# A change to a kernel

A Trainium2 kernel in raw Bass. Each change is traced through the code before it is run; then its result is given, and at the end why.

## The inputs

From the reference program:

~~~python
kernel_name = 'mk_hybrid_d4_jaxref_r8_e2a317'
~~~

The reference program's inputs, by name, type and shape:

~~~text
L0_attn_a_x: float32 [4, 512, 128]
L0_attn_a_rms1_w: float32 [128]
L0_attn_a_rms2_w: float32 [128]
L0_attn_a_in_proj_w: float32 [512, 128]
L0_attn_a_conv_w: float32 [256, 4]
L0_attn_a_conv_b: float32 [256]
L0_attn_a_x_proj_w: float32 [40, 256]
L0_attn_a_dt_proj_w: float32 [256, 8]
L0_attn_a_dt_proj_b: float32 [256]
L0_attn_a_A_log: float32 [256, 16]
L0_attn_a_D_skip: float32 [256]
L0_attn_a_out_proj_w: float32 [128, 256]
L0_attn_a_fc1_w: float32 [256, 128]
L0_attn_a_fc1_b: float32 [256]
L0_attn_a_fc2_w: float32 [256, 256]
L0_attn_a_fc2_b: float32 [256]
L0_attn_a_fc3_w: float32 [128, 256]
L0_attn_a_fc3_b: float32 [128]
L0_attn_b_Wq: float32 [128, 128]
L0_attn_b_bq: float32 [128]
L0_attn_b_Wk: float32 [128, 128]
L0_attn_b_bk: float32 [128]
L0_attn_b_Wv: float32 [128, 128]
L0_attn_b_bv: float32 [128]
L0_attn_b_Wo: float32 [128, 128]
L0_attn_b_bo: float32 [128]
L0_ffn_weight: float32 [128, 128]
L0_ffn_alpha: float32 [1]
L0_ffn_bias: float32 [128]
L1_attn_a_Wq: float32 [128, 128]
L1_attn_a_Wk: float32 [128, 128]
L1_attn_a_Wv: float32 [128, 128]
L1_attn_a_Wo: float32 [128, 128]
L1_attn_a_bo: float32 [128]
L1_attn_b_Wq: float32 [16, 128, 64]
L1_attn_b_Wk: float32 [16, 128, 64]
L1_attn_b_Wv: float32 [16, 128, 64]
L1_attn_b_Wp: float32 [1024, 128]
L1_attn_b_bp: float32 [128]
L1_ffn_k0: bool [256, 512]
L1_ffn_k1: bool [512, 512]
L1_ffn_k2: bool [512, 128]
L1_ffn_s0: float32 []
L1_ffn_s1: float32 []
L1_ffn_s2: float32 []
L2_attn_a_WQ: float32 [128, 128]
L2_attn_a_WK: float32 [128, 128]
L2_attn_a_WV: float32 [128, 128]
L2_attn_b_Wq: float32 [128, 128]
L2_attn_b_bq: float32 [128]
L2_attn_b_Wk: float32 [128, 128]
L2_attn_b_bk: float32 [128]
L2_attn_b_Wv: float32 [128, 128]
L2_attn_b_bv: float32 [128]
L2_attn_b_Wo: float32 [128, 128]
L2_attn_b_bo: float32 [128]
L2_ffn_gate_w: float32 [128, 8]
L2_ffn_gate_b: float32 [8]
L2_ffn_w1: float32 [8, 128, 512]
L2_ffn_b1: float32 [8, 512]
L2_ffn_w2: float32 [8, 512, 128]
L2_ffn_b2: float32 [8, 128]
L3_attn_a_norm_w: float32 [128]
L3_attn_a_norm_b: float32 [128]
L3_attn_a_W_in: float32 [128, 512]
L3_attn_a_conv_w: float32 [256, 4]
L3_attn_a_conv_b: float32 [256]
L3_attn_a_x_proj_w: float32 [256, 33]
L3_attn_a_dt_w: float32 [256]
L3_attn_a_dt_b: float32 [256]
L3_attn_a_A_log: float32 [256, 16]
L3_attn_a_D: float32 [256]
L3_attn_a_W_out: float32 [256, 128]
L3_attn_b_Wq: float32 [128, 128]
L3_attn_b_bq: float32 [128]
L3_attn_b_Wk: float32 [128, 128]
L3_attn_b_bk: float32 [128]
L3_attn_b_Wv: float32 [128, 128]
L3_attn_b_bv: float32 [128]
L3_attn_b_W1: float32 [128, 128]
L3_attn_b_b1: float32 [128]
L3_attn_b_W2: float32 [128, 16]
L3_attn_b_b2: float32 [16]
L3_ffn_w_gate: int32 [384, 128]
L3_ffn_w_up: int32 [384, 128]
L3_ffn_w_down: int32 [128, 384]
~~~

## The kernel

This version passes the check below. Parts that the changes do not touch are left out, as marked.

~~~python
from contextlib import ExitStack
import concourse.bass as bass
from concourse import mybir
P = 128
BATCH = 4
T = 512
NB = 2
H = 16
DH = P // H
KT = T // P
DI = 2 * P
NS = 16
# ... lines 13 to 15 left out
HE = 64
# ... lines 17 to 30 left out
    def w(self, name, a=0, n=None):
        rows, c0, width = self.cols[name]
        return self.weights[0:rows, c0 + a:c0 + a + (width - a if n is None else n)]
# ... lines 34 to 61 left out
class Norm:
    def __init__(self, st, mean_bank, var_bank, out=None):
        self.g, self.mb, self.vb = st.g, mean_bank, var_bank
        self.out = out if out is not None else st.g.xn
# ... lines 66 to 72 left out
        self.done = st.sem("ln_done")
    def tensor(self, pe):
        g = self.g
        for b in range(NB):
            pe.matmul(g.ps[:, self.mb[b], :], g.w("centre"), g.xs[:, b, :], start=True, stop=True).then_inc(self.centred, 1)
# ... lines 78 to 80 left out
    def scalar(self, act):
# ... lines 82 to 86 left out
        for b in range(NB):
# ... lines 88 to 90 left out
            act.activation(self.sq[:, b, :], self.sq[:, b, :], ACT.Exp, scale=-0.5).then_inc(self.rstd, 1)
    def vector(self, dve):
        g = self.g
        for b in range(NB):
            dve.wait_ge(self.rstd, b + 1)
            dve.tensor_tensor(self.out[:, b, :], g.ps[:, self.mb[b], :], self.sq[:, b, :], ALU.mult).then_inc(self.done, 1)
def prepare(g, wd, boold, intd):
    nc = g.nc
    with Stage(g, "prep") as st:
# ... lines 100 to 110 left out
        with nc.Block() as block:
# ... lines 112 to 158 left out
            def _(act):
# ... lines 160 to 163 left out
                act.activation(g.A[:, :, :], g.A[:, :, :], ACT.Copy, scale=-1.0).then_inc(a_ready, 1)
def load_x(g, x_dram, i):
    with Stage(g, "load") as st:
        landed = st.sem("landed")
        with g.nc.Block() as block:
            @block.sync
            def _(sp):
                st.clear_spent(sp)
                sp.sem_clear(g.stored)
                sp.dma_start(g.xs[:, :, :], x_dram[bass.ds(i * NB, NB), :, :].rearrange("b p t -> p b t")).then_inc(landed, 16)
                sp.wait_ge(landed, 16)
def store_x(g, out_dram, i):
    with Stage(g, "store") as st:
        with g.nc.Block() as block:
            @block.sync
            def _(sp):
                st.clear_spent(sp)
                sp.dma_start(out_dram[bass.ds(i * NB, NB), :, :].rearrange("b p t -> p b t"), g.xs[:, :, :]).then_inc(g.stored, 16)
                sp.wait_ge(g.stored, 16)
def ternary_ffn(g, name):
    with Stage(g, name) as st:
        ln = Norm(st, (0, 1), (2, 3))
        out_ready, added = st.sem("out_ready"), st.sem("added")
        with g.nc.Block() as block:
# ... lines 188 to 191 left out
            def _(pe):
                ln.tensor(pe)
                for b in range(NB):
                    pe.wait_ge(ln.done, b + 1)
                    pe.matmul(g.ps[:, 4 + b, :], g.tern[:, :], g.xn[:, b, :], start=True, stop=True).then_inc(out_ready, 1)
# ... lines 197 to 200 left out
            def _(dve):
                ln.vector(dve)
                for b in range(NB):
                    dve.wait_ge(out_ready, b + 1)
                    dve.scalar_tensor_tensor(out=g.xs[:, b, :], in0=g.ps[:, 4 + b, :], scalar=g.w("f0_b"), in1=g.xs[:, b, :],
                                             op0=ALU.add, op1=ALU.add).then_inc(added, 1)
def connection_ffn(g, name):
    w0, w1, w2 = g.conn[:, 0:FF], g.conn[:, FF:FF + FT * FF], g.conn[:, FF + FT * FF:]
    with Stage(g, name) as st:
        ln = Norm(st, (0, 4), (1, 5))
        h = st.sb("h", [P, NB, FT, T])
        hidden, relu, out_ready, added = st.sem("hidden"), st.sem("relu"), st.sem("out_ready"), st.sem("added")
        with g.nc.Block() as block:
# ... lines 214 to 217 left out
            def _(pe):
                ln.tensor(pe)
                for b in range(NB):
                    pe.wait_ge(ln.done, b + 1)
                    for f in range(FT):
                        mm = pe.matmul(g.ps[:, 4 * b + f, :], w0[:, f * P:(f + 1) * P], g.xn[:, b, :], start=True, stop=True)
# ... lines 224 to 237 left out
            def _(act):
                ln.scalar(act)
                for layer in range(2):
                    for b in range(NB):
                        act.wait_ge(hidden, layer * NB + b + 1)
                        act.activation(h[:, b, :, :], g.ps[:, 4 * b:4 * b + FT, :], ACT.Relu, scale=g.s2x[:, layer:layer + 1]).then_inc(relu, 1)
            @block.vector
            def _(dve):
                ln.vector(dve)
                for b in range(NB):
                    dve.wait_ge(out_ready, b + 1)
                    dve.scalar_tensor_tensor(out=g.xs[:, b, :], in0=g.ps[:, 4 * b, :], scalar=g.w("f1_s", 2, 1), in1=g.xs[:, b, :],
                                             op0=ALU.mult, op1=ALU.add).then_inc(added, 1)
def gated_ffn(g, name):
    NH = HID // P
    wg, wu, wd = g.gated[:, 0:HID], g.gated[:, HID:2 * HID], g.gated[:, 2 * HID:]
    with Stage(g, name) as st:
        ln = Norm(st, (0, 4), (1, 5))
# ... lines 256 to 258 left out
        with g.nc.Block() as block:
# ... lines 260 to 263 left out
            def _(pe):
                ln.tensor(pe)
                for b in range(NB):
                    pe.wait_ge(ln.done, b + 1)
                    for f in range(NH):
                        mm = pe.matmul(g.ps[:, 4 * b + f, :], wg[:, f * P:(f + 1) * P], g.xn[:, b, :], start=True, stop=True)
                    mm.then_inc(gate_ready, 1)
                for b in range(NB):
                    pe.wait_ge(half, b + 1)
                    for f in range(NH):
                        mm = pe.matmul(g.ps[:, 4 * b + f, :], wu[:, f * P:(f + 1) * P], g.xn[:, b, :], start=True, stop=True)
# ... lines 275 to 281 left out
            def _(act):
                ln.scalar(act)
                for b in range(NB):
                    act.wait_ge(gate_ready, b + 1)
                    act.activation(th[:, b, :, :], g.ps[:, 4 * b:4 * b + NH, :], ACT.Tanh, scale=0.5).then_inc(tanh_ready, 1)
            @block.vector
            def _(dve):
# ... lines 289 to 298 left out
                for b in range(NB):
                    dve.wait_ge(out_ready, b + 1)
                    dve.tensor_tensor(g.xs[:, b, :], g.xs[:, b, :], g.ps[:, 4 * b + 3, :], ALU.add).then_inc(added, 1)
def expert_ffn(g, name):
    NT = NB * KT
    with Stage(g, name) as st:
        ln = Norm(st, (4, 5), (6, 7))
# ... lines 306 to 322 left out
        with g.nc.Block() as block:
# ... lines 324 to 331 left out
            def _(pe):
                ln.tensor(pe)
                for b in range(NB):
                    pe.wait_ge(ln.done, b + 1)
                    for t in range(KT):
                        mm = pe.matmul(gate[:, b * KT + t, :], g.xn[:, b, t * P:(t + 1) * P], g.w("e2_gw"), start=True, stop=True)
                mm.then_inc(gate_ready, 1)
                def hidden_products(n):
# ... lines 340 to 342 left out
                    for f in range(FT):
                        if n >= 1:
                            pe.wait_ge(relu, (n - 1) * FT + f + 1)
                        elif f == 0:
                            pe.wait_ge(picks, 1)
                        pe.matmul(g.ps[:, f, :], w1[:, e, f * P:(f + 1) * P], g.xn[:, b, :], start=True, stop=True).then_inc(hidden, 1)
# ... lines 349 to 371 left out
            def _(act):
# ... lines 373 to 381 left out
                for n in range(steps):
                    act.wait_ge(spread, n + 1)
                    act.activation(masks[:, n // E, n % E, :], g.ps[:, 4 + n % 2, :], ACT.Copy).then_inc(mask_in, 1)
# ... lines 385 to 418 left out
            def _(pool):
                pool.wait_ge(ln.done, NB)
                for n in range(steps):
# ... lines 422 to 425 left out
                    pool.tensor_tensor(g.xs[:, b, :], g.xs[:, b, :], part[:, n % 2, :], ALU.add).then_inc(added, 1)
def single_head_attention(g, name):
    scale = P ** -0.5
    with Stage(g, name) as st:
        ln = Norm(st, (0, 1), (2, 3))
# ... lines 431 to 440 left out
        proj, proj_in = st.sem("proj"), st.sem("proj_in")
# ... lines 442 to 444 left out
        with g.nc.Block() as block:
# ... lines 446 to 449 left out
            def _(pe):
                ln.tensor(pe)
                for b in range(NB):
                    at = 4 - 4 * b
                    pe.wait_ge(ln.done, b + 1)
                    pe.matmul(g.ps[:, at, :], g.w("s2_wq"), g.xn[:, b, :], start=True, stop=True).then_inc(proj, 1)
                    pe.matmul(g.ps[:, at + 1, :], g.w("s2_wk"), g.xn[:, b, :], start=True, stop=True).then_inc(proj, 1)
                    for t in range(KT):
                        mm = pe.matmul(g.ps[:, at + 2, t * P:(t + 1) * P], g.xn[:, b, t * P:(t + 1) * P], g.w("s2_wv"), start=True, stop=True)
                    mm.then_inc(proj, 1)
                pe.wait_ge(proj_in, 3 * NB)
                def scores(n):
                    b, t = n // KT, n % KT
                    if n >= 2:
                        pe.wait_ge(scaled, n - 1)
                    pe.matmul(g.ps[:, n % 2, 0:(t + 1) * P], q[:, b, t * P:(t + 1) * P], k[:, b, 0:(t + 1) * P],
                              start=True, stop=True).then_inc(score, 1)
                scores(0)
                for n in range(NB * KT):
                    b, t = n // KT, n % KT
                    if n + 1 < NB * KT:
                        scores(n + 1)
# ... lines 472 to 482 left out
            def _(act):
                ln.scalar(act)
                for b in range(NB):
                    at = 4 - 4 * b
                    act.wait_ge(proj, 3 * b + 3)
                    act.activation(q[:, b, :], g.ps[:, at, :], ACT.Copy).then_inc(proj_in, 1)
                    act.activation(k[:, b, :], g.ps[:, at + 1, :], ACT.Copy).then_inc(proj_in, 1)
                    act.activation(v[:, b, :, :], g.ps[:, at + 2, :].rearrange("p (t c) -> p t c", c=P), ACT.Copy).then_inc(proj_in, 1)
                for n in range(NB * KT):
# ... lines 492 to 497 left out
                    if n >= 1:
# ... lines 499 to 502 left out
                        act.activation(prt[:, (n - 1) % 2, 0:w, :], g.ps[:, 2 + (n - 1) % 2, 0:w * P].rearrange("p (t c) -> p t c", c=P),
                                       ACT.Copy).then_inc(turned_in, 1)
# ... lines 505 to 507 left out
                act.activation(prt[:, (n - 1) % 2, :, :], g.ps[:, 2 + (n - 1) % 2, :].rearrange("p (t c) -> p t c", c=P),
                               ACT.Copy).then_inc(turned_in, 1)
            @block.vector
            def _(dve):
                ln.vector(dve)
                for n in range(NB * KT):
# ... lines 514 to 518 left out
                    dve.tensor_scalar(s[:, n % 2, 0:w], g.ps[:, n % 2, 0:w], scale, None, ALU.mult).then_inc(scaled, 1)
# ... lines 520 to 534 left out
                for b in range(NB):
                    dve.wait_ge(out_ready, (b + 1) * KT)
                    dve.tensor_tensor(g.xs[:, b, :], g.xs[:, b, :], g.ps[:, 4 + b, :], ALU.add).then_inc(added, 1)
def linear_attention(g, name):
    NT = NB * KT
    BY_DVE = 4
    with Stage(g, name) as st:
        ln = Norm(st, (0, 1), (2, 3))
# ... lines 543 to 549 left out
        at = st.sb("at", [P, 2, H, P])
# ... lines 551 to 553 left out
        proj, low, ex, feat, v_ready = (st.sem(n) for n in ("proj", "low", "ex", "feat", "v_ready"))
# ... lines 555 to 558 left out
        with g.nc.Block() as block:
# ... lines 560 to 563 left out
            def _(pe):
                ln.tensor(pe)
                def project_qk(b, bank):
                    pe.matmul(g.ps[:, bank, :], g.w("l1_wq"), g.xn[:, b, :], start=True, stop=True).then_inc(proj, 1)
                    pe.matmul(g.ps[:, bank + 1, :], g.w("l1_wk"), g.xn[:, b, :], start=True, stop=True).then_inc(proj, 1)
                def project_kv(b, bank):
                    for j, wt in enumerate(("l1_wk", "l1_wv")):
                        for t in range(KT):
                            mm = pe.matmul(g.ps[:, bank + j, t * P:(t + 1) * P], g.xn[:, b, t * P:(t + 1) * P], g.w(wt), start=True, stop=True)
                        mm.then_inc(proj, 1)
# ... lines 574 to 593 left out
                pe.wait_ge(ln.done, 1)
                project_qk(0, 4)
                project_kv(0, 6)
                pe.wait_ge(ln.done, NB)
# ... lines 598 to 605 left out
                for i in range(NT):
# ... lines 607 to 626 left out
                    for c in range(4):
                        for r in range(4):
                            mm = pe.matmul(dst[32 * r:32 * r + 32, :], vpad[:, i, 4 * r + c, :], at[:, i % 2, 4 * r + c, :],
# ... lines 630 to 652 left out
            def _(act):
                ln.scalar(act)
                def exponent(b, j, bank):
                    act.wait_ge(proj, 4 * b + j + 1)
                    if b > 0:
                        act.wait_ge(feat, 3 * (b - 1) + j + 1)
                    act.activation(e[:, j, :], g.ps[:, bank, :], ACT.Relu, scale=-1.0).then_inc(low, 1)
                    act.wait_ge(low, 3 * b + j + 1)
                    act.activation(e[:, j, :], e[:, j, :], ACT.Exp, scale=-1.0).then_inc(ex, 1)
                def take_v(b, bank):
                    act.wait_ge(proj, 4 * b + 4)
                    act.activation(v[:, b, :, :], g.ps[:, bank, :].rearrange("p (t c) -> p t c", c=P), ACT.Copy).then_inc(v_ready, 1)
# ... lines 665 to 667 left out
                def take_scores(i):
# ... lines 669 to 671 left out
                    for r in range(BY_DVE, 4):
                        ins = act.activation(at[:, i % 2, 4 * r:4 * r + 4, :], g.ps[:, 4 + r, :].rearrange("p (r c) -> p r c", c=P), ACT.Copy)
# ... lines 674 to 691 left out
            def _(pool):
# ... lines 693 to 703 left out
                for i in range(NT):
                    if BY_DVE < 4:
                        pool.wait_ge(att_copy, i + 1)
                        part = at[:, i % 2, 4 * BY_DVE:H, :]
# ... lines 708 to 715 left out
            def _(dve):
                ln.vector(dve)
                def feature(b, j, bank):
                    out = (q[:, b, :], k[:, b, :], kt[:, b, :, :].rearrange("p t c -> p (t c)"))[j]
                    dve.wait_ge(ex, 3 * b + j + 1)
                    dve.scalar_tensor_tensor(out=out, in0=g.ps[:, bank, :], scalar=0.0, in1=e[:, j, :], op0=ALU.max, op1=ALU.add).then_inc(feat, 1)
# ... lines 722 to 745 left out
                for i in range(NT):
# ... lines 747 to 749 left out
                    for r in range(BY_DVE):
                        ins = dve.tensor_tensor(at[:, i % 2, 4 * r:4 * r + 4, :], g.ps[:, 4 + r, :].rearrange("p (r c) -> p r c", c=P),
# ... lines 752 to 766 left out
                    if i == 6:
                        dve.wait_ge(out_ready, 1)
                        dve.scalar_tensor_tensor(out=g.xs[:, 0, :], in0=g.ps[:, 0, :], scalar=g.w("l1_bo"), in1=g.xs[:, 0, :],
# ... lines 770 to 772 left out
                dve.scalar_tensor_tensor(out=g.xs[:, 1, :], in0=g.ps[:, 1, :], scalar=g.w("l1_bo"), in1=g.xs[:, 1, :],
                                         op0=ALU.add, op1=ALU.add).then_inc(added, 1)
def mamba(g, name, w, variant):
# ... lines 776 to 779 left out
    B_ROW, C_ROW, SUM, DECAY = 0, 1, 2, 4
# ... lines 781 to 788 left out
    with st:
        ln = Norm(st, (0, 1), (2, 3))
# ... lines 791 to 815 left out
        def decay_banks(n):
            at = DECAY + 2 * (n % 2)
            return g.ps[:, at:at + 2, :]
# ... lines 819 to 823 left out
        with g.nc.Block() as block:
# ... lines 825 to 937 left out
            def _(act):
# ... lines 939 to 942 left out
                for b in range(NB):
# ... lines 944 to 946 left out
                    act.activation(y[:, b, 1, :], ln.sq[:, b, :], ACT.Exp, scale=-1.0).then_inc(inv_var, 1)
                    act.activation(y[:, b, 0, :], ln.sq[:, b, :], ACT.Exp, scale=-0.5).then_inc(ln.rstd, 1)
                for b in range(NB):
# ... lines 950 to 952 left out
                    act.activation(y[:, b, 1, :], y[:, b, 1, :], ACT.Exp, scale=-0.5).then_inc(again_r, 1)
# ... lines 954 to 956 left out
                def tanh_z(b):
                    act.wait_ge(z, b + 1)
                    act.activation(gate[:, b, :, :], g.ps[:, GATE[b]:GATE[b] + 2, :], ACT.Tanh, scale=0.5).then_inc(z_tanh, 1)
                def take_x(b):
                    act.wait_ge(xp, b + 1)
                    act.activation(dbc[:, b, :], g.ps[0:KP, XP[b], :], ACT.Copy).then_inc(xp_in, 1)
# ... lines 963 to 966 left out
                def dt_decay(b):
                    act.wait_ge(dt_abs, 2 * b + 2)
                    act.activation(du[:, b, :, :], du[:, b, :, :], ACT.Exp, scale=-1.0).then_inc(dt_exp, 1)
# ... lines 970 to 972 left out
                def decays(n):
# ... lines 974 to 980 left out
                    for k in range(2):
                        ins = act.activation(decay_banks(n)[:, k, 1:], dt[:, b, k, 1:], ACT.Exp, scale=g.A[:, variant, k * NS + s:k * NS + s + 1])
                    ins.then_inc(decay, 1)
                def take_b(n):
# ... lines 985 to 987 left out
                    act.activation(bs[:, n % DEEP, :], g.ps[:, B_ROW, :], ACT.Copy).then_inc(b_in, 1)
                def take_c(n):
# ... lines 990 to 992 left out
                    act.activation(cs[:, by_pool(n) % 2, :], g.ps[:, C_ROW, :], ACT.Copy).then_inc(c_in, 1)
# ... lines 994 to 1025 left out
                if variant == 0:
# ... lines 1027 to 1029 left out
                    for b in range(NB):
# ... lines 1031 to 1033 left out
                        act.activation(ln.sq[:, b, :], ln.sq[:, b, :], ACT.Exp, scale=-0.5).then_inc(rms_r, 1)
# ... lines 1035 to 1040 left out
            def _(pool):
# ... lines 1042 to 1058 left out
                def split_rows(part):
# ... lines 1060 to 1065 left out
                    elif part == 1:
# ... lines 1067 to 1094 left out
            def _(dve):
                for b in range(NB):
# ... lines 1097 to 1099 left out
                    dve.tensor_tensor(g.xn[:, b, :], g.ps[:, ln.mb[b], :], y[:, b, 0, :], ALU.mult).then_inc(ln.done, 1)
                for b in range(NB):
                    dve.wait_ge(again_r, b + 1)
                    dve.wait_ge(ln.done, b + 1)
                    dst = xin[:, b, 3:3 + T]
                    ins = dve.scalar_tensor_tensor(out=dst, in0=g.xn[:, b, :], scalar=g.w(scale_of), in1=y[:, b, 1, :], op0=ALU.mult, op1=ALU.mult)
# ... lines 1106 to 1184 left out
                if variant == 0:
                    for b in range(NB):
                        dve.wait_ge(out_ready, b + 1)
                        dve.tensor_tensor(ln.xc[:, b, :], g.xn[:, b, :], g.ps[:, 4 + b, :], ALU.add).then_inc(added, 1)
                    for b in range(NB):
# ... lines 1190 to 1193 left out
                        dve.tensor_tensor(g.xs[:, b, :], g.xs[:, b, :], ln.xc[:, b, :], ALU.add).then_inc(resid, 1)
                    for b in range(NB):
                        dve.wait_ge(mlp_h, 2 * NB + b + 1)
                        dve.wait_ge(resid, NB)
                        dve.scalar_tensor_tensor(out=g.xs[:, b, :], in0=g.ps[:, 6 + b, :], scalar=g.w("m0_fc3b"), in1=g.xs[:, b, :],
                                                 op0=ALU.add, op1=ALU.add).then_inc(resid, 1)
                else:
                    for b in range(NB):
                        dve.wait_ge(out_ready, b + 1)
                        dve.tensor_tensor(ln.sq[:, b, :], g.xn[:, b, :], g.ps[:, 4 + b, :], ALU.add).then_inc(added, 1)
                        dve.wait_ge(added, b + 1)
                        dve.tensor_tensor(g.xs[:, b, :], g.xs[:, b, :], ln.sq[:, b, :], ALU.add).then_inc(resid, 1)
# ... lines 1206 to 1210 left out
def narrow_attention(g, name, w, causal, scale):
    LEAD = 33 if causal else 28
    LAG = 4 if causal else 3
    UN = NB * 4
    SLOTS = 8 * UN
# ... lines 1216 to 1220 left out
    HALF = P // 2
    ONES_PAIR = 1.0 + 0x3F80 / 2.0 ** 23
    with Stage(g, name) as st:
        ln = Norm(st, (4, 5), (6, 7))
# ... lines 1225 to 1232 left out
        mx = st.sb("mx", [P, UN, 16])
# ... lines 1234 to 1237 left out
        att = g.xn[:, 0, :].rearrange("p (t n x) -> p t n x", n=8, x=16)
        def at(c):
            return ln.sq[:, c, :] if c < 2 else v[:, c - 2, :, :].rearrange("p t c -> p (t c)")
        proj, proj_in, v_in, zero, ones_put, vpad_ready, att_zero = (
            st.sem(n) for n in ("proj", "proj_in", "v_in", "zero", "ones_put", "vpad_ready", "att_zero"))
# ... lines 1243 to 1247 left out
        score, prob, masked, pv, copied, inverse, scaled, at_ready, added = (
            st.sem(n) for n in ("score", "prob", "masked", "pv", "copied", "inverse", "scaled", "at_ready", "added"))
# ... lines 1250 to 1252 left out
        def tops_before(s):
            return min(17 * UN, LEAD + -(-17 * s // 8))
# ... lines 1255 to 1265 left out
        with g.nc.Block() as block:
            @block.sync
            def _(sp):
# ... lines 1269 to 1291 left out
                for u in range(UN):
                    send_max(u)
                    if u + AHEAD < UN:
# ... lines 1295 to 1305 left out
            def _(pe):
                ln.tensor(pe)
                for b in range(NB):
                    pe.wait_ge(ln.done, b + 1)
                    qb, kb, vb = ((0, 1, 2), (3, 6, 7))[b]
                    pe.matmul(g.ps[:, qb, :], g.w(w + "_wq"), g.xn[:, b, :], start=True, stop=True)
                    pe.matmul(g.ps[:, kb, :], g.w(w + "_wk"), g.xn[:, b, :], start=True, stop=True).then_inc(proj, 1)
                    for t in range(KT):
                        mm = pe.matmul(g.ps[:, vb, t * P:(t + 1) * P], g.xn[:, b, t * P:(t + 1) * P], g.w(w + "_wv"), start=True, stop=True)
                    mm.then_inc(proj, 1)
# ... lines 1316 to 1319 left out
                def top_scores(e, a):
                    u, n = a // 17, a % 17
                    b, i, bank = u // 4, u % 4, next_bank(e)
                    if n == 16:
                        pe.wait_ge(top_in, e)
                        pe.transpose(g.ps[0:16, bank, 0:P], mx[:, u, :], g.w("ident")).then_inc(top, 1)
# ... lines 1326 to 1330 left out
                    pe.matmul(g.ps[:, bank, 0:span(t)], qs[r:r + HALF, b, 2 * i + c, t * P:(t + 1) * P],
                              ks[r:r + HALF, b, 2 * i + c, 0:span(t)], start=True, stop=True).then_inc(top, 1)
                def scores(s):
                    u, kt, half = s // 8, s // 2 % 4, s % 2
                    b, i, q0 = u // 4, u % 4, first(s // 2 % 4)
                    if kt == 0 and half == 0:
                        pe.wait_ge(m_rows, 64 * (u + 1))
                    if s >= 2:
                        pe.wait_ge(prob, s - 1)
                    for x in range(2):
                        r, bank = HALF * x, 2 * (s % 2) + x
                        mm = pe.matmul(g.ps[:, bank, q0:T], ks[r:r + HALF, b, 2 * i + half, kt * P:(kt + 1) * P],
                                       qs[r:r + HALF, b, 2 * i + half, q0:T], start=True, stop=True)
                    mm.then_inc(score, 1)
# ... lines 1345 to 1359 left out
                def turn(e, c):
                    bank = next_bank(e)
                    pe.wait_ge(copied, c + 1)
                    for t in range(KT):
                        mm = pe.transpose(g.ps[:, bank, t * P:(t + 1) * P], acc[:, c % 2, t * P:(t + 1) * P], g.w("ident"))
                    mm.then_inc(top, 1)
                def turn_back(e, c):
                    bank = next_bank(e)
                    pe.wait_ge(scaled, c + 1)
                    for t in range(KT):
                        mm = pe.transpose(g.ps[:, bank, t * P:(t + 1) * P], att[:, t, :, :].rearrange("p n x -> p (n x)"), g.w("ident"))
                    mm.then_inc(top, 1)
                def output(e, b):
                    bank = next_bank(e)
                    pe.wait_ge(at_ready, 2 * b + 2)
                    for c in range(2):
                        mm = pe.matmul(g.ps[:, bank, :], g.w(w + "_wo", c * P, P), at(2 * b + c), start=(c == 0), stop=(c == 1))
                    mm.then_inc(top, 1)
                pe.wait_ge(proj_in, 2 * NB)
# ... lines 1379 to 1381 left out
                for s in range(SLOTS):
                    scores(s)
# ... lines 1384 to 1398 left out
                for n in range((SLOTS - 1 - LAG) // 2 + 1, 4 * UN):
# ... lines 1400 to 1404 left out
            def _(act):
                ln.scalar(act)
                for b in range(NB):
                    act.wait_ge(proj, 2 * b + 2)
                    act.activation(v[:, b, :, :], g.ps[:, (2, 7)[b], :].rearrange("p (t c) -> p t c", c=P), ACT.Copy).then_inc(v_in, 1)
# ... lines 1410 to 1417 left out
                def copy_sums(c):
# ... lines 1419 to 1422 left out
                    act.activation(acc[:, c % 2, :], g.ps[:, 7, :], ACT.Copy).then_inc(copied, 1)
# ... lines 1424 to 1433 left out
            def _(pool):
# ... lines 1435 to 1443 left out
                pool.wait_ge(proj, 2 * NB)
                pool.memset(g.xn[:, 0, :], 0.0).then_inc(att_zero, 1)
# ... lines 1446 to 1450 left out
                pool.wait_ge(proj_in, 2 * NB)
# ... lines 1452 to 1472 left out
                if causal:
                    zero_fill = pool.to_reg(0.0)
                    cut_max(1)
                    for s in range(SLOTS):
                        drop_future(s)
                        if s % 8 == 7 and s // 8 + 2 < UN:
                            cut_max(s // 8 + 2)
                else:
                    for u in range(1, UN):
                        cut_max(u)
            @block.vector
            def _(dve):
                ln.vector(dve)
                def take(b):
                    dve.wait_ge(proj, 2 * b + 1)
                    dve.wait_ge(ln.done, NB)
                    qb, kb = ((0, 1), (3, 6))[b]
                    dve.tensor_scalar(val[b][:, 0, :], g.ps[:, qb, :], g.w(w + "_bq"), scale, ALU.add, ALU.mult).then_inc(proj_in, 1)
                    dve.tensor_scalar(val[b][:, 1, :], g.ps[:, kb, :], g.w(w + "_bk"), None, ALU.add).then_inc(proj_in, 1)
                take(0)
                dve.wait_ge(proj_in, 2)
# ... lines 1494 to 1499 left out
                take(1)
                def maxima(e, a):
                    u, n, bank = a // 17, a % 17, 4 + e % 3
                    dve.wait_ge(top, e + 1)
                    if n < 16:
                        col, t = 8 * (n % 2) + n // 2, n // 2 % 4
                        if causal:
                            dve.tensor_tensor_reduce(unmasked[:, e % 3, 0:span(t)], g.ps[:, bank, 0:span(t)], g.w("causal_row", T - span(t)), 1.0, -3e38,
                                                     ALU.add, ALU.max, mx[:, u, col:col + 1]).then_inc(top_in, 1)
                        else:
                            dve.tensor_reduce(mx[:, u, col:col + 1], g.ps[:, bank, 0:T], AX.X, ALU.max).then_inc(top_in, 1)
                        return
                    if u >= 2:
                        dve.wait_ge(m_lo, u - 1)
                    dve.tensor_scalar(mt[:, u % 2, :], g.ps[0:16, bank, 0:P], -1.0, None, ALU.mult).then_inc(top_in, 1)
                    dve.wait_ge(top_in, e + 1)
                    dve.sem_inc(max_in, 1)
                def divide(e, c):
                    rows = g.ps[:, 4 + e % 3, :].rearrange("p (t n x) -> p t n x", n=8, x=16)
                    dve.wait_ge(top, e + 1)
                    dve.reciprocal(inv[:, :, :], rows[:, :, :, DH]).then_inc(inverse, 1)
                    dve.wait_ge(inverse, c + 1)
                    dve.wait_ge(att_zero, 1)
                    dve.tensor_tensor(att[:, :, :, 0:DH], rows[:, :, :, 0:DH], bcast(inv[:, :, :], 3, DH), ALU.mult).then_inc(scaled, 1)
                    dve.wait_ge(scaled, c + 1)
                    dve.sem_inc(top_in, 1)
                def take_at(e, c):
                    dve.wait_ge(top, e + 1)
                    dve.wait_ge(cut_pool, PARTS)
                    dve.wait_ge(vpad_ready, 2 * NB)
                    dve.tensor_scalar(at(c), g.ps[:, 4 + e % 3, :], g.w(w + "_bv", c % 2, 1), None, ALU.add).then_inc(at_ready, 1)
                    dve.wait_ge(at_ready, c + 1)
                    dve.sem_inc(top_in, 1)
                def output(e, b):
                    dve.wait_ge(top, e + 1)
                    dve.scalar_tensor_tensor(out=g.xs[:, b, :], in0=g.ps[:, 4 + e % 3, :], scalar=g.w(w + "_bo"), in1=g.xs[:, b, :],
                                             op0=ALU.add, op1=ALU.add).then_inc(top_in, 1)
                for a in range(LEAD):
                    maxima(a, a)
                e = LEAD
                for s in range(SLOTS):
                    for a in range(tops_before(s), tops_before(s + 1)):
                        maxima(e, a)
                        e += 1
                    c = (s - TURN) // 16
                    if s == TURN + 16 * c and c >= 0:
                        divide(e, c)
                        e += 1
                    if s == TURN + 2 + 16 * c and c >= 0:
                        take_at(e, c)
                        e += 1
                    if s == TURN + 4 + 16 * c and c >= 0 and c % 2 == 1:
                        output(e, c // 2)
                        e += 1
                divide(e, 2 * NB - 1)
                take_at(e + 1, 2 * NB - 1)
                output(e + 2, NB - 1)
                dve.wait_ge(top_in, e + 3)
def wide_attention(g, name):
    PAIRS = H // 2
    UN = NB * PAIRS
    STEPS = UN * KT
    scale = HE ** -0.5
    with Stage(g, name) as st:
        ln = Norm(st, (0, 2), (1, 3))
        q = st.sb("q", [P, 3, T])
        k = st.sb("k", [P, 3, T])
        v = st.sb("v", [P, 4, KT, P])
        pr = st.sb("pr", [P, 2, 2, T])
        prt = st.sb("prt", [P, 2, 2, KT, T])
        m = st.sb("m", [P, 2, 2])
        mneg = st.sb("mneg", [P, 2, 2])
        total = st.sb("total", [P, 2, KT, 2])
        inv = st.sb("inv", [P, 2, KT, 2])
        invb = st.sb("invb", [P, T])
        at = st.sb("at", [P, 2, PAIRS, T])
        proj, proj_in, score, max_raw, max_in, prob, turned, turned_dve, turned_act = (
# ... lines 1577 to 1583 stand in the diff
                st.clear_spent(sp)
            @block.tensor
            def _(pe):
# ... lines 1587 to 1600 stand in the diff
                    if t == 0:
                        pe.wait_ge(proj_in, 3 * u + 2)
                    if s >= 2:
                        pe.wait_ge(prob, 2 * (s - 1))
                    for h in range(2):
                        mm = pe.matmul(g.ps[:, 2 * (s % 2) + h, :], q[HE * h:HE * h + HE, u % 3, t * P:(t + 1) * P],
                                       k[HE * h:HE * h + HE, u % 3, :], start=True, stop=True)
                    mm.then_inc(score, 1)
                def turn(s):
                    for h in range(2):
# ... lines 1611 to 1616 stand in the diff
                def products(u, j):
# ... lines 1618 to 1624 stand in the diff
                        mm = pe.matmul(g.ps[HE * h:HE * h + HE, PV, :], v[:, u % 4, j, HE * h:HE * h + HE], prt[:, u % 2, h, j, :],
                                       start=(j == 0), stop=(j == KT - 1), skip_group_check=True)
                    if j == KT - 1:
                        mm.then_inc(pv, 1)
                def denominators(u):
                    pe.wait_ge(inverse, u + 1)
                    pe.wait_ge(proj_in, min(3 * (u + 3), 3 * UN))
                    for t in range(KT):
                        for h in range(2):
                            mm = pe.matmul(g.ps[HE * h:HE * h + HE, SMALL, t * P:(t + 1) * P], widen(inv[:, u % 2, t, h:h + 1], HE), g.w("ident"),
# ... lines 1635 to 1654 stand in the diff
                        denominators(u - 1)
                        if u % PAIRS == 1 and u > 1:
                            output(u // PAIRS - 1)
                    if t >= 1 and u + 2 < UN:
                        if t == 1 and u > 1 and u % PAIRS == 1:
                            pe.wait_ge(added, u // PAIRS)
                        project(u + 2, t - 1)
                    turn(s)
                denominators(UN - 1)
                for j in range(KT):
                    products(UN - 1, j)
                output(NB - 1)
            @block.scalar
            def _(act):
                ln.scalar(act)
                def take(u, j):
                    act.wait_ge(proj, 3 * u + j + 1)
# ... lines 1672 to 1682 stand in the diff
                    if t == 0 and u >= 2:
                        act.wait_ge(inverse, u - 1)
                    for h in range(2):
                        if s >= 2:
                            act.wait_ge(turned, 2 * (s - 2) + h + 1)
                        act.activation(pr[:, s % 2, h, :], g.ps[:, 2 * (s % 2) + h, :], ACT.Exp, bias=mneg[:, s % 2, h:h + 1],
                                       accum_out=total[:, u % 2, t, h:h + 1]).then_inc(prob, 1)
                def take_spread(u):
                    act.wait_ge(spread, u + 1)
# ... lines 1692 to 1701 stand in the diff
                        exps(s + 1)
                    if t == 0 and u >= 1:
                        take_spread(u - 1)
                    if t >= 1 and u + 2 < UN:
                        take(u + 2, t - 1)
                    act.wait_ge(turned, 2 * s + 2)
                    if t == 0 and u >= 2:
                        act.wait_ge(pv, u - 1)
                    act.activation(prt[:, u % 2, 1, :, t * P:(t + 1) * P], g.ps[:, 5, :].rearrange("p (j c) -> p j c", c=P), ACT.Copy).then_inc(turned_act, 1)
                take_spread(UN - 1)
            @block.vector
            def _(dve):
                ln.vector(dve)
                def maxima(s):
                    dve.wait_ge(score, s + 1)
                    if s >= 2:
                        dve.wait_ge(prob, 2 * (s - 1))
                    dve.tensor_reduce(m[:, s % 2, :], g.ps[:, 2 * (s % 2):2 * (s % 2) + 2, :], AX.X, ALU.max).then_inc(max_raw, 1)
                    dve.wait_ge(max_raw, s + 1)
                    dve.tensor_scalar(mneg[:, s % 2, :], m[:, s % 2, :], -1.0, None, ALU.mult).then_inc(max_in, 1)
                def normalise(u):
                    dve.wait_ge(spread_in, u + 1)
                    dve.wait_ge(pv, u + 1)
# ... lines 1725 to 1731 stand in the diff
                    u, t = s // KT, s % KT
                    if s + 1 < STEPS:
                        maxima(s + 1)
                    if t == 0 and u > 1 and u % PAIRS == 1:
                        output(u // PAIRS - 1)
                    dve.wait_ge(turned, 2 * s + 1)
                    if t == 0 and u >= 2:
                        dve.wait_ge(pv, u - 1)
                    dve.tensor_copy(prt[:, u % 2, 0, :, t * P:(t + 1) * P], g.ps[:, 4, :].rearrange("p (j c) -> p j c", c=P)).then_inc(turned_dve, 1)
                    if t == 3:
                        dve.wait_ge(prob, 2 * s + 2)
                        if u >= 2:
                            dve.wait_ge(spread, u - 1)
                        dve.reciprocal(inv[:, u % 2, :, :], total[:, u % 2, :, :]).then_inc(inverse, 1)
                        if u >= 1:
                            normalise(u - 1)
                normalise(UN - 1)
                output(NB - 1)
def relu_attention(g, name):
    UN = NB * 4
    XS = 2 * NB
    AFTER = 5
    with Stage(g, name) as st:
        ln = Norm(st, (0, 1), (2, 3))
        xm = st.sb("xm", [P, NB, T])
        mean = st.sb("mean", [P, NB, 2])
        rows = st.sb("rows", [P, 2, KT, P])
        rt = st.sb("rt", [P, 2, T])
        hid = st.sb("hid", [P, 2, T])
        z = st.sb("z", [P, XS, T])
        sums = st.sb("sums", [P, XS, 3])
        var = st.sb("var", [P, NB])
        std = st.sb("std", [P, NB])
        rest = st.sb("rest", [P, NB, T])
        zc = st.sb("zc", [P, NB, T], BF16)
        row = st.sb("row", [H, NB, T])
        zk = st.sb("zk", [P, NB, KT, H])
        v = st.sb("v", [P, NB, KT, P])
        vpad = st.sb("vpad", [P, NB, KT, H, 32])
        qb = st.sb("qb", [P, 2, 4, T])
        re = st.sb("re", [P, 3, 4, T])
        acc = st.sb("acc", [P, 2, T])
        mean_sum, mean_in, xm_in, raw_rows, rows_in, raw_v, v_in, ones_put, zero, vpad_ready = (
            st.sem(n) for n in ("mean_sum", "mean_in", "xm_in", "raw_rows", "rows_in", "raw_v", "v_in", "ones_put", "zero", "vpad_ready"))
        turned, turned_in, hidden, hid_in, zraw, z_in, z_mean, z_c, z_sq, z_var, z_log, z_std, z_ready, q_ready = (
            st.sem(n) for n in ("turned", "turned_in", "hidden", "hid_in", "zraw", "z_in", "z_mean", "z_c", "z_sq", "z_var", "z_log", "z_std", "z_ready", "q_ready"))
        k_sum, row_in, hi, rest1, mid, rest2, lo, zk_turned, zk_in = (
            st.sem(n) for n in ("k_sum", "row_in", "hi", "rest1", "mid", "rest2", "lo", "zk_turned", "zk_in"))
        spread_q, qb_in, relu_dve, relu_act, pv, copied, norm_sum, natural = (
            st.sem(n) for n in ("spread_q", "qb_in", "relu_dve", "relu_act", "pv", "copied", "norm_sum", "natural"))
        norm_max, norm_log, norm_guess, newton, norm_inv, done, added = (
            st.sem(n) for n in ("norm_max", "norm_log", "norm_guess", "newton", "norm_inv", "done", "added"))
        def split_q(eng, ready, b):
            src = z[:, 2 * b, :]
            eng.wait_ge(ready, 1 + 2 * b)
            eng.tensor_copy(zc[:, b, :], src).then_inc(hi, 1)
            eng.wait_ge(hi, b + 1)
            eng.tensor_tensor(rest[64:128, b, :], src[64:128, :], zc[64:128, b, :], ALU.subtract).then_inc(rest1, 1)
            eng.wait_ge(rest1, b + 1)
            eng.tensor_copy(zc[64:128, b, :], rest[64:128, b, :]).then_inc(mid, 1)
            eng.wait_ge(mid, b + 1)
            eng.tensor_tensor(rest[96:128, b, :], rest[96:128, b, :], zc[96:128, b, :], ALU.subtract).then_inc(rest2, 1)
            eng.wait_ge(rest2, b + 1)
            eng.tensor_copy(zc[96:128, b, :], rest[96:128, b, :]).then_inc(lo, 1)
        with g.nc.Block() as block:
            @block.sync
            def _(sp):
                st.clear_spent(sp)
            @block.tensor
            def _(pe):
                ln.tensor(pe)
                def make_rows(x):
                    b, wt = x // 2, g.w(("r3_wq", "r3_wk")[x % 2]).rearrange("e (t c f) -> e t c f", c=4, f=DH)
                    pe.wait_ge(ln.done, b + 1)
                    if x >= 2:
                        pe.wait_ge(rows_in, x - 1)
                    for s in range(16):
                        for c in range(4):
                            dst = g.ps[32 * c:32 * c + 32, 4 + x % 2, :].rearrange("p (t s f) -> p t s f", s=16, f=DH)[:, :, s, :]
                            mm = pe.matmul(dst, g.xn[:, b, s:T:16], wt[:, :, c, :], start=True, stop=True, skip_group_check=True)
# ... lines 1812 to 1829 left out
                def scores(x):
                    pe.wait_ge(hid_in, x + 1)
                    if x == 1:
                        pe.wait_ge(z_in, 1)
                    pe.matmul(g.ps[:, 7 if x < 2 else 2 + x, :], g.w("r3_w2"), hid[:, x % 2, :], start=True, stop=True).then_inc(zraw, 1)
# ... lines 1835 to 1847 left out
                scores(0)
                scores(1)
# ... lines 1850 to 1868 left out
                def finish(b):
# ... lines 1870 to 1873 left out
                    else:
                        pe.wait_ge(norm_max, b)
                        pe.wait_ge(done, b)
# ... lines 1877 to 1885 left out
                for n in range(4 * UN):
                    b, i, t = n // 16, n // 4 % 4, n % 4
                    if n == 2:
                        scores(2)
                        scores(3)
                    if n == 11:
                        turn_keys(1)
                    if t == 2 and n // 4 + 2 < UN:
# ... lines 1894 to 1914 left out
            def _(act):
# ... lines 1916 to 1922 left out
                def take_turned(x):
# ... lines 1924 to 1926 left out
                    act.activation(rt[:, x % 2, :], g.ps[:, x % 2, :], ACT.Copy).then_inc(turned_in, 1)
# ... lines 1928 to 1932 left out
                def inverse_std(b):
                    act.wait_ge(z_var, b + 1)
                    act.activation(var[:, b:b + 1], var[:, b:b + 1], ACT.Ln, scale=0.5 / T, bias=g.w("eps6")).then_inc(z_log, 1)
                    act.wait_ge(z_log, b + 1)
                    act.activation(std[:, b:b + 1], var[:, b:b + 1], ACT.Exp, scale=-0.5).then_inc(z_std, 1)
                def take_keys(b):
                    act.wait_ge(zk_turned, b + 1)
                    act.activation(zk[:, b, :, :], g.ps[:, 7 - 3 * b, 0:KT * H].rearrange("p (t h) -> p t h", h=H), ACT.Copy, scale=-1.0).then_inc(zk_in, 1)
# ... lines 1941 to 1955 left out
                def copy_sums(a):
# ... lines 1957 to 1959 left out
                    act.activation(acc[:, a % 2, :], g.ps[:, 6 + a % 2, :], ACT.Copy).then_inc(copied, 1)
                def take_q(u):
# ... lines 1962 to 1965 left out
                    act.activation(qb[:, u % 2, :, :], g.ps[:, 0:4, :], ACT.Copy).then_inc(qb_in, 1)
                def guess():
# ... lines 1968 to 1970 left out
                    act.activation(ln.xc[:, 1, :], ln.xc[:, 1, :], ACT.Exp, scale=-1.0).then_inc(norm_guess, 1)
                take_q(0)
                for u in range(UN):
                    b, i = u // 4, u % 4
                    act.wait_ge(zk_in, b + 1)
                    if u + 1 < UN:
# ... lines 1977 to 2035 left out
            def _(dve):
                ln.vector(dve)
                def centre(b):
                    dve.wait_ge(ln.done, b + 1)
                    dve.tensor_reduce(mean[:, b, 0:1], g.xn[:, b, :], AX.X, ALU.add).then_inc(mean_sum, 1)
# ... lines 2041 to 2043 left out
                    dve.tensor_scalar(xm[:, b, :], g.xn[:, b, :], mean[:, b, 1:2], None, ALU.subtract).then_inc(xm_in, 1)
# ... lines 2045 to 2079 left out
                def normalise(b):
# ... lines 2081 to 2085 left out
                    dve.tensor_tensor(ln.sq[:, b, :], g.ps[:, 5, :], ln.xc[:, 1, :], ALU.mult).then_inc(done, 1)
                    dve.wait_ge(done, b + 1)
                    dve.tensor_tensor(g.xs[:, b, :], g.xs[:, b, :], ln.sq[:, b, :], ALU.add).then_inc(added, 1)
                split_q(dve, q_ready, 0)
                dve.wait_ge(zk_in, 1)
                for u in range(UN):
# ... lines 2092 to 2110 left out
def network(nc, x_dram, wd, experts, boold, intd, out_dram, cols):
    ctx = ExitStack()
    with ctx:
# ... lines 2114 to 2123 left out
        g.xs = sb("xs", [P, NB, T])
        g.xn = sb("xn", [P, NB, T])
        g.ps = ctx.enter_context(nc.psum_tensor("ps", [P, 8, T], F32))
# ... lines 2127 to 2155 left out
def _pack(inp):
# ... lines 2157 to 2242 left out
    for n in "qkv":
        put(f"w1_w{n}", a(f"L1_attn_b_W{n}").transpose(1, 0, 2).reshape(128, 1024))
    put("w1_wp", a("L1_attn_b_Wp").reshape(64, 8, 2, 128).transpose(2, 0, 1, 3).reshape(128, 1024))
    put("w1_bp", col(a("L1_attn_b_bp")))
# ... lines 2247 to 2275 left out
    cols, at = {}, 0
    for name, m in parts:
        cols[name] = (m.shape[0], at, m.shape[1])
        at += m.shape[1]
    blob = np.zeros((128, at), f)
# ... lines 2281 to 2299 left out
~~~

## The check

Each version is built for the chip and then run in the instruction-level simulator with its race detector on. The run must end, and the outputs must be finite and agree with the reference within bounds. A version can fail by a data race, a semaphore race, a deadlock, NaN or inf, wrong values, a read of memory that it has not written, or a refusal by the build. The simulator fills memory that was never written with NaN and refuses most reads of bytes that still belong to an earlier tile. The race detector takes semaphore waits and drains, with what follows from them, as order. Queue order serves between TensorE's matmuls and transposes, except in the row-tile case below; on another engine it does not order a compute instruction's write after an earlier compute instruction's read, whatever the distance. It also counts as data races, when nothing orders them, two engines on one PSUM bank and 32-partition quadrant, reads included; two matmuls from different row tiles of one tiling mode into one bank and quadrant; and two Pool instructions in which different Q7 cores both read or both write the same 16 partitions, the cores being counted from each operand's start partition. A wait on an engine's compute instruction covers its earlier compute instructions. Most reads of SBUF or PSUM bytes last written under another tensor's name are refused, padding included.

## Change 1, to the kernel above

~~~diff
--- before.py
+++ after.py
@@ -1577,7 +1577,10 @@
             st.sem(n) for n in ("proj", "proj_in", "score", "max_raw", "max_in", "prob", "turned", "turned_dve", "turned_act"))
         inverse, spread, spread_in, pv, at_ready, out_ready, added = (
             st.sem(n) for n in ("inverse", "spread", "spread_in", "pv", "at_ready", "out_ready", "added"))
-        SMALL, PV = 6, 7
+        SMALL, PV, LAST = 6, 7, 4
+        OPENING = (SMALL, PV, 4, 5, SMALL, PV)
+        def proj_bank(u, j):
+            return OPENING[3 * u + j] if u < 2 else SMALL
         with g.nc.Block() as block:
             @block.sync
             def _(sp):
@@ -1587,14 +1590,18 @@
                 ln.tensor(pe)
                 def project(u, j):
                     b, p = u // PAIRS, u % PAIRS
-                    pe.wait_ge(proj_in, 3 * u + j)
+                    at_bank = proj_bank(u, j)
+                    if u >= 2:
+                        pe.wait_ge(proj_in, 3 * u + j)
+                    elif u == 1 and j >= 1:
+                        pe.wait_ge(proj_in, j)
                     if u >= 3 and j == 0:
                         pe.wait_ge(spread_in, u - 2)
                     if j < 2:
-                        pe.matmul(g.ps[:, SMALL, :], g.w("w1_w" + "kq"[j], p * P, P), g.xn[:, b, :], start=True, stop=True).then_inc(proj, 1)
+                        pe.matmul(g.ps[:, at_bank, :], g.w("w1_w" + "kq"[j], p * P, P), g.xn[:, b, :], start=True, stop=True).then_inc(proj, 1)
                         return
                     for t in range(KT):
-                        mm = pe.matmul(g.ps[:, SMALL, t * P:(t + 1) * P], g.xn[:, b, t * P:(t + 1) * P], g.w("w1_wv", p * P, P), start=True, stop=True)
+                        mm = pe.matmul(g.ps[:, at_bank, t * P:(t + 1) * P], g.xn[:, b, t * P:(t + 1) * P], g.w("w1_wv", p * P, P), start=True, stop=True)
                     mm.then_inc(proj, 1)
                 def scores(s):
                     u, t = s // KT, s % KT
@@ -1611,6 +1618,8 @@
                         pe.wait_ge(prob, 2 * s + h + 1)
                         if s >= 1:
                             pe.wait_ge((turned_dve, turned_act)[h], s)
+                        else:
+                            pe.wait_ge(proj_in, 3 + h)
                         for j in range(KT):
                             mm = pe.transpose(g.ps[:, 4 + h, j * P:(j + 1) * P], pr[:, s % 2, h, j * P:(j + 1) * P], g.w("ident"))
                         mm.then_inc(turned, 1)
@@ -1618,7 +1627,7 @@
                     if j == 0:
                         pe.wait_ge(turned_dve, KT * (u + 1))
                         pe.wait_ge(turned_act, KT * (u + 1))
-                        pe.wait_ge(proj_in, 3 * u + 3)
+                        pe.wait_ge(proj_in, 3 * u + 3 if u else 6)
                         if u >= 1:
                             pe.wait_ge(at_ready, u)
                     for h in range(2):
@@ -1635,20 +1644,32 @@
                                            start=True, stop=True, skip_group_check=True)
                     mm.then_inc(spread, 1)
                 def output(b):
-                    pe.wait_ge(at_ready, PAIRS * (b + 1))
-                    pe.wait_ge(spread_in, min(PAIRS * (b + 1) + 1, UN))
+                    bank = SMALL
+                    if b == NB - 1:
+                        bank = LAST
+                        pe.wait_ge(turned_dve, STEPS)
+                        pe.wait_ge(at_ready, UN - 1)
+                    else:
+                        pe.wait_ge(at_ready, PAIRS * (b + 1))
+                        pe.wait_ge(spread_in, PAIRS * (b + 1) + 1)
                     for p in range(PAIRS):
-                        mm = pe.matmul(g.ps[:, SMALL, :], g.w("w1_wp", p * P, P), at[:, b % 2, p, :], start=(p == 0), stop=(p == PAIRS - 1))
+                        if b == NB - 1 and p == PAIRS - 1:
+                            pe.wait_ge(at_ready, UN)
+                        mm = pe.matmul(g.ps[:, bank, :], g.w("w1_wp", p * P, P), at[:, b % 2, p, :], start=(p == 0), stop=(p == PAIRS - 1))
                     mm.then_inc(out_ready, 1)
+                pe.wait_ge(ln.done, 1)
+                for j in range(3):
+                    project(0, j)
+                scores(0)
+                project(1, 0)
                 pe.wait_ge(ln.done, NB)
-                for u in range(2):
-                    for j in range(3):
-                        project(u, j)
-                scores(0)
                 for s in range(STEPS):
                     u, t = s // KT, s % KT
                     if s + 1 < STEPS:
                         scores(s + 1)
+                    if s == 0:
+                        project(1, 1)
+                        project(1, 2)
                     if u >= 1:
                         products(u - 1, t)
                     if t == 0 and u >= 1:
@@ -1672,11 +1693,11 @@
                     if j == 2:
                         if u >= 4:
                             act.wait_ge(pv, u - 3)
-                        act.activation(v[:, u % 4, :, :], g.ps[:, SMALL, :].rearrange("p (t c) -> p t c", c=P), ACT.Copy).then_inc(proj_in, 1)
+                        act.activation(v[:, u % 4, :, :], g.ps[:, proj_bank(u, j), :].rearrange("p (t c) -> p t c", c=P), ACT.Copy).then_inc(proj_in, 1)
                         return
                     if u >= 3:
                         act.wait_ge(score, KT * (u - 2))
-                    act.activation((k, q)[j][:, u % 3, :], g.ps[:, SMALL, :], ACT.Copy, scale=scale if j else 1.0).then_inc(proj_in, 1)
+                    act.activation((k, q)[j][:, u % 3, :], g.ps[:, proj_bank(u, j), :], ACT.Copy, scale=scale if j else 1.0).then_inc(proj_in, 1)
                 def exps(s):
                     u, t = s // KT, s % KT
                     act.wait_ge(max_in, s + 1)
@@ -1692,10 +1713,12 @@
                     if u >= 1:
                         act.wait_ge(at_ready, u)
                     act.activation(invb[:, :], g.ps[:, SMALL, :], ACT.Copy).then_inc(spread_in, 1)
-                for u in range(2):
-                    for j in range(3):
-                        take(u, j)
+                for j in range(3):
+                    take(0, j)
+                take(1, 0)
                 exps(0)
+                take(1, 1)
+                take(1, 2)
                 for s in range(STEPS):
                     u, t = s // KT, s % KT
                     if s + 1 < STEPS:
@@ -1725,7 +1748,7 @@
                     dve.tensor_tensor(at[:, u // PAIRS % 2, u % PAIRS, :], g.ps[:, PV, :], invb[:, :], ALU.mult).then_inc(at_ready, 1)
                 def output(b):
                     dve.wait_ge(out_ready, b + 1)
-                    dve.scalar_tensor_tensor(out=g.xs[:, b, :], in0=g.ps[:, SMALL, :], scalar=g.w("w1_bp"), in1=g.xs[:, b, :],
+                    dve.scalar_tensor_tensor(out=g.xs[:, b, :], in0=g.ps[:, LAST if b == NB - 1 else SMALL, :], scalar=g.w("w1_bp"), in1=g.xs[:, b, :],
                                              op0=ALU.add, op1=ALU.add).then_inc(added, 1)
                 maxima(0)
                 for s in range(STEPS):
~~~

### Trace

1. The hunks in order.
 - Constants: `SMALL, PV, LAST = 6, 7, 4`, plus `OPENING` and `proj_bank`, which give the u<2 projections banks 6,7,4 (u=0) and 5,6,7 (u=1).
 - `project`: uses `at_bank`, with changed `proj_in` waits.
 - `turn`: s=0 gains `proj_in >= 3 + h` for banks 4 and 5.
 - `products`: u=0 waits `proj_in >= 6`.
 - PE `output`: the last batch moves to bank 4, with waits on `turned_dve` and `at_ready`.
 - PE opening: starts on `ln.done >= 1`, scores(0) moves earlier, and project(1,1) and (1,2) move into s=0.
 - ACT `take`: reads `proj_bank`. ACT opening: exps(0) goes between take(1,0) and take(1,1).
 - DVE `output`: reads `LAST` for b=1.

2. Names and sizes. PAIRS=8, UN=16, STEPS=64. `OPENING[3*u+j]` spans 0..5, and the function returns 6 for u>=2. `at_bank` and `bank` do not shadow the SBUF tensor `at`. No tile is added. The readers of banks 4 and 5 are ACT and DVE, which may read PSUM, and TensorE writes it. Each output is one 512-column fp32 bank. The operands are legal.

3. Opening input: does project(0,j) read `xn` too early? It reads `g.xn[:, b, :]` with b = u // 8 = 0. DVE's multiply for b=0 increments `done` to 1, and PE waits `ln.done >= 1`. project(1,0) also has b=0. `xn[:, 1]` is first read by project(8,0), long after `pe.wait_ge(ln.done, NB)`. Every read has its writer behind it.

4. Norm banks. `Norm(st, (0, 2), (1, 3))` puts b=0 in banks 0 and 1, and b=1 in banks 2 and 3. scores(0) now runs before `ln.done >= 2` and writes banks 2*0+h, so 0 and 1. Is anyone still reading these? DVE's read of bank 0 is the `done` 1 instruction. ACT's norm reads all lie in `ln.scalar`, ahead of its takes, and scores(0) waits `proj_in >= 2`, an ACT increment after them. DVE may meanwhile read bank 2 for b=1, a different bank. scores(1) writes banks 2 and 3 but stands after `pe.wait_ge(ln.done, NB)`. The move respects both halves.

5. Opening bank reuse on PE.
 - project(0,0), (0,1) and (0,2) write 6, 7 and 4; project(1,0) writes 5. These are first uses in this stage, since norm stays in 0..3, so no wait is needed.
 - project(1,1) rewrites 6 after `proj_in >= 1`, which take(0,0) sets after reading 6.
 - project(1,2) rewrites 7 after `proj_in >= 2`, set by take(0,1).
 - project(2,0) at s=1 rewrites 6 with `proj_in >= 6`; take(1,1) was the fifth. Then (2,1) waits 7 and (2,2) waits 8, each covering the prior take on 6.

6. Does ACT read the matching bank? take(u,j) waits `proj >= 3*u + j + 1`. PE's increment order is (0,0),(0,1),(0,2),(1,0),(1,1),(1,2), giving 1..6. take(1,0) sees 4 and reads bank 5; take(1,1) sees 5 and reads 6; take(1,2) sees 6 and reads 7. The `proj_in` order on ACT is also 1..6, exps(0) incrementing only `prob`. One engine increments each semaphore, so a threshold names one increment.

7. Transposes against the takes in banks 4 and 5. turn(0) h=0 writes bank 4 after `proj_in >= 3`, which is take(0,2). h=1 writes bank 5 after `proj_in >= 4`, which is take(1,0). For s=1 the waits are `turned_dve >= 1` and `turned_act >= 1`, the preceding evacuations. DVE reads bank 4 only after `turned >= 1`, so it cannot meet ACT's take of that bank.

8. PV bank 7. products(0,0) at s=4 writes it. Its last opening reader is take(1,2), `proj_in` 6, and the line reads `3 * u + 3 if u else 6`. For u=1 it waits 6 and `at_ready >= 1`, so DVE's normalise(0) has read it; u=15 waits 48 and `at_ready >= 15`. denominators(0) on bank 6 waits `proj_in >= 9`. Both banks are handed over.

9. Could the new order deadlock? PE: three projections, then scores(0) needing `proj_in` 2, which ACT's first takes give. project(1,0) follows and releases take(1,0). exps(0) needs `max_in` 1, which DVE gives after `score` 1, already issued. PE's s=0 then runs scores(1), with no t==0 or s>=2 wait, and project(1,1),(1,2), whose waits are met, before turn(0) needs `prob`. ACT finishes exps(0), then takes at `proj` 5 and 6, then exps(1) once DVE's maxima(1) has run. DVE's maxima(1) needs `score` 2 only. scores(4), issued at s=3, needs `proj_in` 5, already reached. No cycle closes.

10. Middle trip: output(0) at u=9, t=0. It keeps bank 6, waiting `at_ready >= 8` and `spread_in >= 9`. The old min(9, 16) gives the same number. denominators(8) has just written bank 6 and take_spread(8) gives `spread_in` 9. project(11,0) still waits `added >= 1`, so DVE's bank 6 read is finished.

11. Last output, bank 4. The removed wait is `spread_in >= 16`, which guarded bank 6, now not written. Bank 4's last reader is DVE's copy at s=63, bringing `turned_dve` to 64 = STEPS, and PE waits for that. Inputs `at[:, 1, p]` for p=0..6 are u=8..14, ready at `at_ready` 15; p=7 is u=15 and has its own wait at 16. The wait inside the accumulation changes no bank: start only at p=0, and no other matmul writes bank 4 in between. normalise(15) needs `spread_in` 16 and `pv` 16, both from work issued before output(1), so the inner wait ends. During this time ACT may read bank 6 and DVE bank 7, neither being 4. DVE reads bank 4 after `out_ready >= 2`, incremented by the group's last matmul.

12. Row tiles. The score matmuls for h=0 and h=1 use row halves 0-63 and 64-127, but land in banks 0 and 1 (or 2 and 3) separately. Projections, products, transposes and the last output contract 128 rows. The Trainium skill's PSUM page forbids different row tiles in one bank × quadrant at once; the new sharing of 4, 5, 6 and 7 adds no such pair, and earlier norm writes to banks 0 and 1 are finished by step 4.

13. Weighing. The riskiest new access is turn(0) overwriting banks 4 and 5 after they held the opening v and k projections; `pe.wait_ge(proj_in, 3 + h)` closes it. The bank 7 handover is closed by the `6`, and the last output by `turned_dve >= STEPS`. Norm's inner lines are left out, but the waits cover whatever they do on ACT and DVE. No fault was found, so the forecast is that the version passes.

Verdict before the run: it passes the check (chance of passing: 94 in 100).

### Result

The version passed the check.

## Why change 1 passed

A near version failed with a data race:

~~~text
PsumBankConflict: PSUM bank conflict (core 0): PE WRITE(ps) and the earlier DVE READ(ps) both use PSUM bank 2, partitions 0-31, and nothing orders them: the earlier instruction is DVE instruction #361 and engine PE is only synchronized with DVE instructions through #360.
Prior Instruction I-6028 : DVE TensorTensor wait:S[L1b_ln_rstd]>=2 out=[dt.float32@xn_set+512:[[1024, 128], [1, 512]]] in=[dt.float32@ps_set+1024:[[4096, 128], [1, 512]], dt.float32@L1b_ln_sq_set+512:[[1024, 128], [1, 512]]] op=AluOpType.mult  update:S[L1b_ln_done]++1
[cut]
~~~

From that version to this one:

~~~diff
--- before.py
+++ after.py
@@ -1663,4 +1663,5 @@
                 scores(0)
                 project(1, 0)
+                pe.wait_ge(ln.done, NB)
                 for s in range(STEPS):
                     u, t = s // KT, s % KT
@@ -1670,5 +1671,4 @@
                         project(1, 1)
                         project(1, 2)
-                        pe.wait_ge(ln.done, NB)
                     if u >= 1:
                         products(u - 1, t)
~~~

The weak point is the opening, where score matmuls now run while the norm may still be finishing. With `Norm(st, (0, 2), (1, 3))`, batch 1's centred values sit in bank 2. `dve.tensor_tensor(self.out[:, b, :], g.ps[:, self.mb[b], :], ...)` reads that bank and raises `done` to 2. `scores(0)` writes banks 0 and 1 only, and PE has already waited `ln.done` >= 1 and, inside `scores`, `proj_in` >= 2. The first trip of the loop calls `scores(1)`, whose target `2 * (s % 2) + h` gives banks 2 and 3. `pe.wait_ge(ln.done, NB)` stands just before the loop, so DVE's bank 2 read is over by then.

The near version puts that wait inside the s == 0 branch, after `project(1, 2)` and so after `scores(1)`. Its message names a DVE TensorTensor reading `ps_set+1024`, which at 512 columns a bank is bank 2. That instruction waits `L1b_ln_rstd` >= 2 and increments `L1b_ln_done`, while PE is synchronized only through the previous DVE instruction. The PE write is not printed in full; it is likely the h = 0 matmul of `scores(1)`. The rule is the checker's and the PSUM page's: two engines on one bank and quadrant need an order.

On a chip. No chip run of this version is shown, and a pass in the simulator leaves that open.

The trace in hindsight. The forecast was right. Step 4 decided it: it placed `scores(0)` in banks 0 and 1, `scores(1)` in banks 2 and 3, and tied the second to `pe.wait_ge(ln.done, NB)`. The near run confirms that this wait is needed. 

Recounted: `OPENING` gives 6, 7, 4 and 5, 6, 7; `project(2, 0)` waits 6; `output(0)` waits `spread_in` 9; the last output waits `turned_dve` 64, then `at_ready` 15 and 16. Step 13 ranked `turn(0)` as the riskiest access, while the near version failed at the bank 2 handover. Steps 4 and 13 rested partly on the left-out lines of `Norm.scalar`; the pass settles that doubt for the simulator. The late-output order in step 11 also held there.

To carry over. When work is hoisted above a wait for the whole norm, list the PSUM bank of each hoisted matmul and of the first loop trip's lookahead call. Then check that the remaining wait covers the other engine's last read of each of those banks.
